# A change to a kernel

A Trainium2 kernel in raw Bass for eight cores. Each change is traced through the code before it is run; then its result is given, and at the end why.

## The inputs

From the reference program:

~~~python
kernel_name = 'mk_adj_preln_d1_adj_r2_ed9cec'
_drawn_inputs = setup_inputs
def setup_inputs(seed: int=0):
    np.random.seed(seed)
    _w = jnp.asarray
    def _rec_inputs():
        import jax
        import jax.numpy as jnp
        _gk = jax.random.key(seed)
        x = -0.0004039 + 1 * jax.random.normal(jax.random.fold_in(_gk, 1), (64, 128, 384), jnp.float32)
        _a = jax.random.bernoulli(jax.random.fold_in(_gk, 2), 0.015625, (64, 128, 128))
        _a = jnp.logical_or(_a, jnp.swapaxes(_a, -1, -2))
        _a = jnp.logical_or(_a, jnp.eye(128, dtype=bool))
        _af = _a.astype(jnp.float32)
        adj = _af
        return (x, adj)
    x, adj = _rec_inputs()
    def _L0_gnn_setup():
        import jax, jax.numpy as jnp
        import numpy as np
        B, S, H, L = (32, 256, 384, 2)
        def _layer_norm(z, a, b, eps=0.001):
            mu = jnp.mean(z, axis=-1, keepdims=True)
            sigma = jnp.std(z, axis=-1, keepdims=True, ddof=1)
            return (z - mu) / (sigma + eps) * a + b
        key = jax.random.key(seed)
        ks = jax.random.split(key, 6)
        hidden_state = jax.random.normal(ks[0], (B, S, H), dtype=jnp.float32)
        adjacency_matrix = (jax.random.uniform(ks[1], (B, S, S)) < 0.2).astype(jnp.float32)
        W_left = 0.05 * jax.random.normal(ks[2], (L, H, H), dtype=jnp.float32)
        W_right = 0.05 * jax.random.normal(ks[3], (L, H, H), dtype=jnp.float32)
        W_lin = 0.05 * jax.random.normal(ks[4], (L, H, H), dtype=jnp.float32)
        b_lin = jnp.zeros((L, H), dtype=jnp.float32)
        ln_a = jnp.ones((L, H), dtype=jnp.float32)
        ln_b = jnp.zeros((L, H), dtype=jnp.float32)
        return {'hidden_state': hidden_state, 'adjacency_matrix': adjacency_matrix, 'W_left': W_left, 'W_right': W_right, 'W_lin': W_lin, 'b_lin': b_lin, 'ln_a': ln_a, 'ln_b': ln_b}
    _L0_gnn_all = _L0_gnn_setup()
    _L0_gnn_in = {k: v for k, v in _L0_gnn_all.items() if k in ('W_left', 'W_right', 'W_lin', 'b_lin', 'ln_a', 'ln_b')}
    del _L0_gnn_all
    return {'x': x, 'adj': adj, 'L0_gnn_W_left': _L0_gnn_in['W_left'], 'L0_gnn_W_right': _L0_gnn_in['W_right'], 'L0_gnn_W_lin': _L0_gnn_in['W_lin'], 'L0_gnn_b_lin': _L0_gnn_in['b_lin'], 'L0_gnn_ln_a': _L0_gnn_in['ln_a'], 'L0_gnn_ln_b': _L0_gnn_in['ln_b']}
def setup_inputs(seed=0):
    import zlib
    import numpy as np
    out = dict(_drawn_inputs(seed))
    spreads = {'L0_gnn_b_lin': (0.0, 0.1), 'L0_gnn_ln_a': (1.0, 0.2), 'L0_gnn_ln_b': (0.0, 0.1)}
    factors = {}
    for name, (base, spread) in spreads.items():
        noise = np.random.default_rng([zlib.crc32(name.encode()), seed]).standard_normal(out[name].shape)
        drawn = base * np.exp(spread * noise) if base else spread * noise
        out[name] = jnp.asarray(drawn.astype(out[name].dtype))
    for name, factor in factors.items():
        out[name] = (out[name] * factor).astype(out[name].dtype)
    return out
~~~

## The kernel

This version passes the check below. Parts that the changes do not touch are left out, as marked.

~~~python
import concourse.bass as bass
from concourse import mybir
from contextlib import ExitStack
def adj_gnn_kernel(nc, x, adj, adj_turned, W_left, W_right, W_lin_turned, b_lin, ln_a, ln_b, out):
    f32 = mybir.dt.float32
    f32r = mybir.dt.float32r
    ALU = mybir.AluOpType
    ACT = mybir.ActivationFunctionType
    BATCHES, S, H = x.shape
    LAYERS = W_left.shape[0]
    GROUP = 4
    GROUPS = BATCHES // GROUP
    TURNS = LAYERS * GROUPS
    LAST = TURNS - 1
    PAIRS = GROUP // 2
    CH = H // 128
    COLS = GROUP * S
    HW = H + 2
    BLOCKS = 2 * CH
    INV_TEMPER = 1.0 / float(H) ** 0.5
    DDOF = (H / (H - 1.0)) ** 0.5
    EPS_LN, EPS_IN, EPS_SUM = 1e-3, 1e-5, 1e-10
    WARM = 9
    HI, LO = 0, 1
    PASSES = ((HI, HI), (HI, LO), (LO, HI))
    WEIGHTS_LAST = ((HI, HI), (LO, HI), (HI, LO))
    LEFT, RIGHT, LIN = range(3)
    WEIGHTS = ((0, LIN), (0, LEFT), (0, RIGHT), (1, LEFT), (1, RIGHT), (1, LIN))
    RAWS = 3
    def layer_of(t):
        return t // GROUPS
    def group_of(t):
        return t % GROUPS
    x_g = x.rearrange("(g b) s h -> g s b h", b=GROUP)
# ... lines 35 to 38 left out
    with ctx:
        def sb(name, shape, dt=f32):
            return ctx.enter_context(nc.sbuf_tensor(name, shape, dt))
        def sem(name):
            return ctx.enter_context(nc.semaphore(name))
        def sems(name, n):
            return [sem(f"{name}{i}") for i in range(n)]
        w_raw = sb("w_raw", [128, RAWS, CH, H])
        w = [sb(f"w{p}", [128, LAYERS, 3, CH, H], f32r) for p in (HI, LO)]
        bias_row = sb("bias_row", [128, LAYERS, H])
        bias_half = [sb(f"bias_half{p}", [128, H], f32r) for p in (HI, LO)]
        mean_of_rows = sb("mean_of_rows", [128, 128], f32r)
        a_row = sb("a_row", [128, H])
# ... lines 52 to 57 left out
        half_pow = sb("half_pow", [128, GROUP])
# ... lines 59 to 69 left out
        hT_full = sb("hT_full", [128, CH, COLS])
# ... lines 71 to 79 left out
        c_mv = sb("c_mv", [128, GROUP, 2])
        c_eps = sb("c_eps", [128, GROUP])
        c_std = sb("c_std", [128, GROUP])
        c_den = sb("c_den", [128, GROUP])
        c_inv = sb("c_inv", [128, GROUP])
        c_shift = sb("c_shift", [128, GROUP])
        bank = ctx.enter_context(nc.psum_tensor("bank", [128, 8, COLS], f32))
        TURN_BANK = 7
        def project_bank(k, first=0, end=GROUP):
            return bank[:, k % 3 + (3 if first else 0), 0:(end - first) * S]
        def blocks_done(t, k, first=0):
            return BLOCKS * (t + first // 2) + k + 1
        def linear_bank(t, b):
            if t == LAST:
                return bank[:, (TURN_BANK, 1, TURN_BANK, 3)[b]]
            return bank[:, 3 + b if t == 0 else 3 + b % 2]
        def units(t):
            return ((0, 2), (2, 3), (3, 4)) if t == LAST else ((0, 2), (2, 4))
        def unit_done(t, b):
            return PAIRS * t + [u + 1 for u, (first, end) in enumerate(units(t)) if first <= b < end][0]
        def score_bank(t, u):
            first, end = units(t)[u]
            return bank[:, (0, 0, 1)[u] if t == LAST else 5 + u, 0:(end - first) * 2 * S]
        LAST_CONTEXT = (2, 6, 4, 5)
        def context_bank(t, b):
            return bank[:, LAST_CONTEXT[b] if t == LAST else 3 + b]
        def x_turn_bank(g, b):
            return bank[:, (TURN_BANK, 0, 1, 2)[b] if g == 0 else TURN_BANK]
        def z_turn_bank(c):
            return bank[:, 4 if c == 1 else TURN_BANK]
# ... lines 110 to 112 left out
        raw_loaded = sems("raw_loaded", len(WEIGHTS))
        bias_loaded = sem("bias_loaded")
        vec_loaded = sem("vec_loaded")
        row_loaded = sem("row_loaded")
# ... lines 117 to 120 left out
        weight_hi = sems("weight_hi", len(WEIGHTS))
        weight_lo = sems("weight_lo", len(WEIGHTS))
# ... lines 123 to 150 left out
        context_mm = sem("context_mm")
        ctx_stats = sem("ctx_stats")
        ctx_moments = sem("ctx_moments")
        ctx_eps = sem("ctx_eps")
        ctx_std = sem("ctx_std")
        ctx_den = sem("ctx_den")
        ctx_inv = sem("ctx_inv")
        ctx_shift = sem("ctx_shift")
        ctx_normed_act = sem("ctx_normed_act")
        ctx_normed_dve = sem("ctx_normed_dve")
# ... lines 161 to 163 left out
        zturn_lo = sem("zturn_lo")
# ... lines 165 to 168 left out
        last_relu = sem("last_relu")
        last_done = sem("last_done")
        block = ctx.enter_context(nc.Block())
        VECS = 16 * 2
        ROWS = 16 * 3
        OUT_PARTS = ((out_done, 1, 0, 0, 2), (out_done, 2, 0, 2, 4), (out_done, 3, 1, 0, 2), (out_done, 4, 1, 2, 3),
                     (out_done, 5, 1, 3, 4))
        @block.sync
        def _(sp):
            def load_raw(n):
                layer, m = WEIGHTS[n]
                sp.dma_start(w_raw[:, n % RAWS], (W_left, W_right, W_lin_turned)[m][layer].rearrange(
                    "(c p) h -> p c h", p=128)).then_inc(raw_loaded[n], 16)
            def load_x0(b):
                sp.dma_start(x_in[0][:, b, :], x_g[0][:, b]).then_inc(x0_loaded[b], 16)
            def load_adj(g):
                sp.dma_start(adjT[:, g], adjT_g[g]).then_inc(adj_loaded[g], 16)
                sp.dma_start(adj_in[:, g], adj_g[g]).then_inc(adj_loaded[g], 16)
            def load_lin0(c):
                sp.dma_start(w_raw[:, 0, c], W_lin_turned[0][c * 128:(c + 1) * 128, :]).then_inc(lin0_loaded[c], 16)
            load_x0(0)
            load_x0(1)
            load_lin0(0)
            load_lin0(1)
            load_x0(2)
            load_lin0(2)
            load_x0(3)
            load_raw(1)
            load_raw(2)
            for b in range(GROUP):
                sp.dma_start(x_in[1][:, b, :], x_g[1][:, b]).then_inc(x1_loaded[b], 16)
                if b == 1:
                    sp.dma_start(bias_row[:, 0], b_lin[0:1, :].to_broadcast([128, H])).then_inc(bias_loaded, 16)
            load_adj(0)
            with nc.allow_non_contiguous_dma("a few hundred words, once"):
                sp.dma_start(a_col[:, :], ln_a[0].rearrange("(c p) -> p c", p=128)).then_inc(vec_loaded, 16)
                sp.dma_start(b_col[:, :], ln_b[0].rearrange("(c p) -> p c", p=128)).then_inc(vec_loaded, 16)
            load_adj(1)
            sp.dma_start(bias_row[:, 1], b_lin[1:2, :].to_broadcast([128, H])).then_inc(row_loaded, 16)
            sp.dma_start(a_row[:, :], ln_a[1:2, :].to_broadcast([128, H])).then_inc(row_loaded, 16)
            sp.dma_start(b_row[:, :], ln_b[1:2, :].to_broadcast([128, H])).then_inc(row_loaded, 16)
            for n in range(RAWS, len(WEIGHTS)):
                if n == RAWS:
                    for c in range(CH):
                        sp.wait_ge(lin0_lo[c], 1)
                else:
                    sp.wait_ge(weight_lo[n - RAWS], 1)
                load_raw(n)
            for done, count, g, first, end in OUT_PARTS:
                sp.wait_ge(done, count)
                sp.dma_start(out_g[g][:, first:end], z[g][:, first:end, :]).then_inc(out_stored, 16)
            sp.wait_ge(out_stored, 16 * len(OUT_PARTS))
        @block.tensor
        def _(pe):
            def warm(products):
                pe.wait_ge(const_ready, 1)
                for _ in range(products):
                    pe.matmul(bank[:, 3, 0:128], ident[:, :], ident[:, :], start=True, stop=True)
            def x_turn(g, b):
                pe.wait_ge(x_normed, GROUP * g + b + 1)
                if g:
                    pe.wait_ge(xturn_lo, GROUP + b if b else 1)
                for c in range(CH):
                    mm = pe.transpose(x_turn_bank(g, b)[:, c * 128:(c + 1) * 128],
                                      z[g][:, b, c * 128:(c + 1) * 128], ident[:, :])
                mm.then_inc(xturn_mm, 1)
# ... lines 235 to 247 left out
            def wait_hT(t, half, b=None):
                g = group_of(t)
                if layer_of(t) == 0:
                    pe.wait_ge((xturn_hi, xturn_lo)[half], GROUP * g + (GROUP if b is None else b + 1))
                else:
                    pe.wait_ge((zturn_hi, zturn_lo)[half], CH * (g + 1))
            def project(t, k, first=0, end=GROUP):
                layer, g = layer_of(t), group_of(t)
                m, c = divmod(k, CH)
                n = WEIGHTS.index((layer, m))
                if t == 0 and k < 3:
                    pe.wait_ge(xturn_lo, k + 2)
                elif first and k < 3:
                    pe.wait_ge(ctx_normed_dve, 2 * (t - 1) + k + 1)
                else:
                    pe.wait_ge(project_lo, blocks_done(t, k, first) - 3)
                i = 0
                for ws, hs in PASSES:
                    if k == 0 and hs == HI and ws == HI:
                        wait_hT(t, HI)
                    if k == 0 and hs == LO:
                        wait_hT(t, LO)
                    if c == 0 and ws == LO:
                        pe.wait_ge(weight_lo[n], 1)
                    if c == 0 and ws == HI and hs == HI:
                        pe.wait_ge(weight_hi[n], 1)
                    for o in range(CH):
                        mm = pe.matmul(project_bank(k, first, end), w[ws][:, layer, m, o, c * 128:(c + 1) * 128],
                                       hT[g][hs][:, o, first * S:end * S], start=(i == 0), stop=(i == 3 * CH - 1))
                        i += 1
                mm.then_inc(project_mm, 1)
            def linear(t, b, turn_within=None):
                layer, g = layer_of(t), group_of(t)
                n = WEIGHTS.index((layer, LIN))
                if t == LAST:
                    if b == 1:
                        pe.wait_ge(project_lo, blocks_done(t, 4))
                    elif b == 2:
                        pe.wait_ge(linear_full, GROUP * t + 1)
                    elif b == 3:
                        pe.wait_ge(project_lo, blocks_done(t, 3, 2))
                elif t > 0:
                    if b < 2:
                        pe.wait_ge(ctx_normed_act, 2 * (t - 1) + b + 1)
                        if b == 1 and layer_of(t - 1) == 0:
                            pe.wait_ge(zturn_full, CH * group_of(t - 1) + 2)
                    else:
                        pe.wait_ge(linear_full, GROUP * t + b - 1)
                own_bias = (t, b) == (LAST, GROUP - 1)
                if own_bias:
                    pe.wait_ge(const_base, 6)
                    pe.wait_ge(bias_hi, 1)
                    pe.wait_ge(bias_lo, 1)
                    for half in (HI, LO):
                        pe.matmul(linear_bank(t, b)[:, 0:H], mean_of_rows[:, :], bias_half[half][:, :],
                                  start=(half == HI), stop=False)
                i = 0
                for hs, ws in WEIGHTS_LAST if t == 0 else PASSES:
                    if i == 2 * CH and turn_within is not None:
                        x_turn(*turn_within)
                    if t == 0 and ws == HI:
                        wait_hT(t, hs, b)
                    if b == 0 and n != 0 and (hs, ws) != (LO, HI):
                        pe.wait_ge((weight_hi, weight_lo)[ws][n], 1)
                    for c in range(CH):
                        mm = pe.matmul(linear_bank(t, b)[:, 0:H], hT[g][hs][:, c, b * S:(b + 1) * S],
                                       w[ws][:, layer, LIN, c, :], start=(i == 0 and not own_bias),
                                       stop=(i == 3 * CH - 1))
                        i += 1
                mm.then_inc(linear_mm, 1)
            def first_linears():
                def product(b, hs, ws, c, start=False, stop=False):
                    return pe.matmul(linear_bank(0, b)[:, 0:H], hT[0][hs][:, c, b * S:(b + 1) * S],
                                     w[ws][:, 0, LIN, c, :], start=start, stop=stop)
                for c in range(CH):
                    pe.wait_ge(weight_hi[0], c + 1)
                    for b in range(2):
                        if c == 0:
# ... lines 326 to 340 left out
            def score_part(t, u, b, c):
                first = units(t)[u][0]
                for i, (hs, ns) in enumerate(PASSES):
                    mm = pe.matmul(score_bank(t, u)[:, (b - first) * 2 * S:(b - first + 1) * 2 * S],
                                   hT[group_of(t)][hs][:, c, b * S:(b + 1) * S],
                                   nT[ns][:, c, b, :, :].rearrange("p m i -> p (m i)"),
                                   start=(c == 0 and i == 0), stop=(c == CH - 1 and i == 2))
                return mm
# ... lines 349 to 375 left out
            def context(t, b):
                if t == LAST:
                    if b == 1:
                        pe.wait_ge(ctx_normed_dve, 2 * (t - 1) + GROUP)
                    else:
                        pe.wait_ge(project_lo, blocks_done(t, (5, 0, 4, 5)[b], b))
                else:
                    if b < 2:
                        pe.wait_ge(linear_full, GROUP * t + (b + 1 if t == 0 else b + 3))
                    else:
                        pe.wait_ge(score_sum, PAIRS * t + b - 1)
                for i, (es, ls) in enumerate(PASSES):
                    if i == 0:
                        pe.wait_ge(exp_hi, unit_done(t, b))
                        pe.wait_ge(linear_hi, GROUP * t + b + 1)
# ... lines 391 to 395 left out
                    mm = pe.matmul(context_bank(t, b)[:, 0:wide], expT[es][:, b, :], h_lin[ls][:, b, 0:wide],
                                   start=(i == 0), stop=(i == 2))
                mm.then_inc(context_mm, 1)
            warm(WARM)
            x_turn(0, 0)
# ... lines 401 to 453 left out
        def _(act):
            def weight(n):
                layer, m = WEIGHTS[n]
                act.wait_ge(raw_loaded[n], 16)
                act.activation(w[HI][:, layer, m], w_raw[:, n % RAWS], ACT.Copy).then_inc(weight_hi[n], 1)
            def first_linear_weight(c):
                act.wait_ge(lin0_loaded[c], 16)
                act.activation(w[HI][:, 0, LIN, c], w_raw[:, 0, c], ACT.Copy).then_inc(weight_hi[0], 1)
            def x_turn(g, b):
                act.wait_ge(xturn_mm, GROUP * g + b + 1)
                act.activation(hT[g][HI][:, :, b * S:(b + 1) * S],
                               x_turn_bank(g, b)[:, 0:H].rearrange("p (c s) -> p c s", c=CH),
                               ACT.Relu).then_inc(xturn_hi, 1)
            def x_normalise(b):
                act.wait_ge(x_shifted, b // 2 + 1)
                act.activation(z[1][:, b, :], x_in[1][:, b, :], ACT.Identity, bias=x_shift[:, b:b + 1],
                               scale=x_rstd[:, 1, b:b + 1]).then_inc(x_normed, 1)
            def z_turn(g, c):
                act.wait_ge(zturn_mm, CH * g + c + 1)
                act.activation(hT[g][HI][:, c, :], z_turn_bank(c), ACT.Relu, bias=b_col[:, c:c + 1],
                               scale=a_col[:, c:c + 1]).then_inc(zturn_hi, 1)
                if g:
                    act.wait_ge(zturn_lo, CH * (g - 1) + c + 1)
                act.activation(hT_full[:, c], z_turn_bank(c), ACT.Relu, bias=b_col[:, c:c + 1],
                               scale=a_col[:, c:c + 1]).then_inc(zturn_full, 1)
            def project(t, k, first=0, end=GROUP):
                m, c = divmod(k, CH)
                act.wait_ge(project_mm, blocks_done(t, k, first))
                act.activation(nT[HI][:, c, first:end, m, :],
                               project_bank(k, first, end).rearrange("p (b i) -> p b i", i=S),
                               ACT.Copy).then_inc(project_hi, 1)
            def linear(t, b):
                act.wait_ge(linear_full, GROUP * t + b + 1)
                act.activation(h_lin[HI][:, b, 0:H], lin_full[:, b, :], ACT.Copy).then_inc(linear_hi, 1)
            def linear_with_bias(t, b):
                act.wait_ge(linear_mm, GROUP * t + b + 1)
                act.activation(h_lin[HI][:, b, 0:H], linear_bank(t, b)[:, 0:H], ACT.Copy).then_inc(linear_hi, 1)
            def exponent(t, u):
                first, end = units(t)[u]
                act.wait_ge(score_sum, PAIRS * t + u + 1)
                act.activation(e_full[:, first:end], u_sum[:, first:end], ACT.Exp,
                               scale=INV_TEMPER).then_inc(score_exp, 1)
            def exponent_high(t, u):
                own = slice(*units(t)[u])
                act.wait_ge(exp_masked, PAIRS * t + u + 1)
                act.activation(expT[HI][:, own, :], em_full[:, own], ACT.Copy).then_inc(exp_hi, 1)
            def normalise(t, b):
                act.wait_ge(ctx_shift, t + 1)
                act.activation(z[group_of(t)][:, b, :], context_bank(t, b)[:, 0:H], ACT.Identity,
                               bias=c_shift[:, b:b + 1], scale=c_inv[:, b:b + 1]).then_inc(ctx_normed_act, 1)
            first_linear_weight(0)
            x_turn(0, 0)
# ... lines 506 to 532 left out
            for t in range(1, LAST):
# ... lines 534 to 554 left out
                exponent_high(t, 1)
                linear(t, 3)
                if t == 1:
                    act.wait_ge(row_loaded, ROWS)
                    act.activation(bias_half[HI][:, :], bias_row[:, LAYERS - 1, :], ACT.Copy).then_inc(bias_hi, 1)
            for k in range(BLOCKS):
                project(LAST, k, 0, 2)
            linear(LAST, 0)
            exponent(LAST, 0)
            linear(LAST, 1)
            exponent_high(LAST, 0)
            linear(LAST, 2)
            for k in range(BLOCKS):
                project(LAST, k, 2, 4)
            exponent(LAST, 1)
            exponent_high(LAST, 1)
            exponent(LAST, 2)
            exponent_high(LAST, 2)
            linear_with_bias(LAST, 3)
        @block.vector
        def _(dve):
            def weight(n):
                layer, m = WEIGHTS[n]
                dve.wait_ge(weight_hi[n], 1)
                dve.tensor_tensor(w[LO][:, layer, m], w_raw[:, n % RAWS], w[HI][:, layer, m].bitcast(f32),
                                  ALU.subtract).then_inc(weight_lo[n], 1)
            def first_linear_weight(c):
                dve.wait_ge(weight_hi[0], c + 1)
                dve.tensor_tensor(w[LO][:, 0, LIN, c], w_raw[:, 0, c], w[HI][:, 0, LIN, c].bitcast(f32),
                                  ALU.subtract).then_inc(lin0_lo[c], 1)
            def x_statistics(g, b):
                if g == 0:
                    dve.wait_ge(x0_loaded[b], 16)
                else:
                    dve.wait_ge(x1_loaded[b], 16)
                dve.bn_stats(x_bn[:, g, b, :], x_in[g][:, b, :]).then_inc(x_stats, 1)
            def x_moment(g, b):
                dve.wait_ge(x_stats, GROUP * g + b + 1)
                dve.bn_aggr(x_mv[:, g, b, :], x_bn[:, g, b, :]).then_inc(x_moments, 1)
            def x_epsilon(g, first, end):
                dve.wait_ge(x_moments, GROUP * g + end)
                dve.tensor_scalar(x_var[:, g, first:end], x_mv[:, g, first:end, 1], EPS_IN, None,
                                  ALU.add).then_inc(x_vareps, 1)
            def x_shift_of(first, end, done):
                own = slice(first, end)
                dve.wait_ge(x_scale, done)
                dve.scalar_tensor_tensor(out=x_shift[:, own], in0=x_mv[:, 1, own, 0], scalar=-1.0,
                                         in1=x_rstd[:, 1, own], op0=ALU.mult, op1=ALU.mult).then_inc(x_shifted, 1)
            def x_normalise(b):
                g = 0
                dve.wait_ge(x_scale, b + 1)
                dve.tensor_scalar(z[g][:, b, :], x_in[g][:, b, :], x_mv[:, g, b, 0:1], x_rstd[:, g, b:b + 1],
                                  ALU.subtract, ALU.mult).then_inc(x_normed, 1)
            def x_turn(g, b):
                dve.wait_ge(xturn_hi, GROUP * g + b + 1)
                own = slice(b * S, (b + 1) * S)
                dve.scalar_tensor_tensor(out=hT[g][LO][:, :, own],
                                         in0=x_turn_bank(g, b)[:, 0:H].rearrange("p (c s) -> p c s", c=CH), scalar=0.0,
                                         in1=hT[g][HI][:, :, own].bitcast(f32), op0=ALU.max,
                                         op1=ALU.subtract).then_inc(xturn_lo, 1)
            def z_turn(g, c):
                dve.wait_ge(zturn_hi, CH * g + c + 1)
                dve.wait_ge(zturn_full, CH * g + c + 1)
                dve.tensor_tensor(hT[g][LO][:, c, :], hT_full[:, c], hT[g][HI][:, c, :].bitcast(f32),
                                  ALU.subtract).then_inc(zturn_lo, 1)
            def project(t, k, first=0, end=GROUP):
                m, c = divmod(k, CH)
                dve.wait_ge(project_hi, blocks_done(t, k, first))
                dve.tensor_tensor(nT[LO][:, c, first:end, m, :],
                                  project_bank(k, first, end).rearrange("p (b i) -> p b i", i=S),
                                  nT[HI][:, c, first:end, m, :].bitcast(f32), ALU.subtract).then_inc(project_lo, 1)
            def linear_sum(t, b):
                dve.wait_ge(linear_mm, GROUP * t + b + 1)
                dve.tensor_tensor(lin_full[:, b, :], linear_bank(t, b)[:, 0:H], bias_row[:, layer_of(t), :],
                                  ALU.add).then_inc(linear_full, 1)
            def linear_low(t, b):
                dve.wait_ge(linear_hi, GROUP * t + b + 1)
                dve.tensor_tensor(h_lin[LO][:, b, 0:H], lin_full[:, b, :], h_lin[HI][:, b, 0:H].bitcast(f32),
                                  ALU.subtract).then_inc(linear_lo, 1)
            def linear_low_with_bias(t, b):
                dve.wait_ge(linear_hi, GROUP * t + b + 1)
                dve.tensor_tensor(h_lin[LO][:, b, 0:H], linear_bank(t, b)[:, 0:H], h_lin[HI][:, b, 0:H].bitcast(f32),
                                  ALU.subtract).then_inc(linear_lo, 1)
            def score_mask(t, u):
                g = group_of(t)
                first, end = units(t)[u]
                dve.wait_ge(score_mm, PAIRS * t + u + 1)
                if u == 0:
                    dve.wait_ge(const_ready, 3)
                    dve.wait_ge(mask_made, 3 * (g + 1))
                side = score_bank(t, u).rearrange("p (b m i) -> p b m i", m=2, i=128)
                dve.copy_predicated(out=side[:, :, 0, :], mask=tri[:, :].bitcast(mybir.dt.uint32).unsqueeze(1)
                                    .to_broadcast([128, end - first, 128]),
                                    data=side[:, :, 1, :]).then_inc(score_merged, 1)
            def score_add(t, u):
                first, end = units(t)[u]
                side = score_bank(t, u).rearrange("p (b m i) -> p b m i", m=2, i=128)
                dve.wait_ge(score_merged, PAIRS * t + u + 1)
                dve.tensor_tensor(u_sum[:, first:end], side[:, :, 0, :], mask[:, group_of(t), first:end],
                                  ALU.mult).then_inc(score_sum, 1)
            def exponent_mask(t, u):
                own = slice(*units(t)[u])
                dve.wait_ge(score_exp, PAIRS * t + u + 1)
                dve.tensor_tensor(em_full[:, own], e_full[:, own], adjT[:, group_of(t), own, :],
                                  ALU.mult).then_inc(exp_masked, 1)
            def exponent_low(t, u):
                own = slice(*units(t)[u])
                dve.wait_ge(exp_hi, PAIRS * t + u + 1)
                dve.tensor_tensor(expT[LO][:, own, :], em_full[:, own], expT[HI][:, own, :].bitcast(f32),
                                  ALU.subtract).then_inc(exp_lo, 1)
            def context_stats(t, b):
                dve.wait_ge(context_mm, GROUP * t + b + 1)
                dve.bn_stats(c_bn[:, b, :], context_bank(t, b)[:, 0:H]).then_inc(ctx_stats, 1)
            def context_moments(t, first, end):
                dve.wait_ge(context_mm, GROUP * t + end)
                if t == LAST:
                    for b in range(first, end):
                        dve.tensor_scalar(c_eps[:, b:b + 1], context_bank(t, b)[:, H:H + 1], EPS_SUM, EPS_LN,
                                          ALU.add, ALU.mult).then_inc(ctx_eps, 1)
                else:
                    dve.tensor_scalar(c_eps[:, first:end], bank[:, 3 + first:3 + end, H], EPS_SUM, EPS_LN,
                                      ALU.add, ALU.mult).then_inc(ctx_eps, end - first)
                dve.wait_ge(ctx_stats, GROUP * t + end)
                for b in range(first, end):
                    dve.bn_aggr(c_mv[:, b, :], c_bn[:, b, :]).then_inc(ctx_moments, 1)
            def context_scale(t, first, end, done):
                own = slice(first, end)
                dve.wait_ge(ctx_std, done)
                dve.wait_ge(ctx_eps, GROUP * t + end)
                dve.scalar_tensor_tensor(out=c_den[:, own], in0=c_std[:, own], scalar=DDOF, in1=c_eps[:, own],
                                         op0=ALU.mult, op1=ALU.add).then_inc(ctx_den, 1)
                dve.wait_ge(ctx_den, done)
                dve.reciprocal(c_inv[:, own], c_den[:, own]).then_inc(ctx_inv, 1)
            def context_shift(t, first, end, done):
                own = slice(first, end)
                dve.wait_ge(ctx_inv, done)
                dve.scalar_tensor_tensor(out=c_shift[:, own], in0=c_mv[:, own, 0], scalar=-1.0, in1=c_inv[:, own],
                                         op0=ALU.mult, op1=ALU.mult).then_inc(ctx_shift, 1)
            def normalise(t, b):
                dve.wait_ge(ctx_inv, t + 1)
                dve.tensor_scalar(z[group_of(t)][:, b, :], context_bank(t, b)[:, 0:H], c_mv[:, b, 0:1],
                                  c_inv[:, b:b + 1], ALU.subtract, ALU.mult).then_inc(ctx_normed_dve, 1)
            def scaled_before(t, b):
                return 2 * t + (GROUP - 2 if t == LAST else 0) + b
            def scale(t, b):
                dve.wait_ge(ctx_moments, GROUP * t + b + 1)
                dve.scalar_tensor_tensor(out=z[group_of(t)][:, b, :], in0=context_bank(t, b)[:, 0:H],
                                         scalar=c_mv[:, b, 0:1], in1=a_row[:, :], op0=ALU.subtract,
                                         op1=ALU.mult).then_inc(ctx_normed_dve, 1)
            def shift(t, b, done):
                dve.wait_ge(ctx_inv, done)
                dve.wait_ge(ctx_normed_dve, scaled_before(t, b) + 1)
                dve.scalar_tensor_tensor(out=z[group_of(t)][:, b, :], in0=z[group_of(t)][:, b, :],
                                         scalar=c_inv[:, b:b + 1], in1=b_row[:, :], op0=ALU.mult,
                                         op1=ALU.add).then_inc(out_shifted_dve, 1)
            def residual(t, first, end):
                g = group_of(t)
                dve.wait_ge(out_shifted_dve, GROUP * g + end)
                own = slice(first, end)
                dve.scalar_tensor_tensor(out=z[g][:, own, :], in0=z[g][:, own, :], scalar=0.0, in1=x_in[g][:, own, :],
                                         op0=ALU.max, op1=ALU.add).then_inc(out_done, 1)
            for b in range(2):
                x_statistics(0, b)
# ... lines 718 to 778 left out
            for t in range(1, LAST):
# ... lines 780 to 816 left out
                linear_low(t, 2)
                linear_low(t, 3)
                if t == 1:
                    dve.wait_ge(row_loaded, ROWS)
                    dve.wait_ge(bias_hi, 1)
                    dve.tensor_tensor(bias_half[LO][:, :], bias_row[:, LAYERS - 1, :],
                                      bias_half[HI][:, :].bitcast(f32), ALU.subtract).then_inc(bias_lo, 1)
            t = LAST
            project(t, 0, 0, 2)
            project(t, 1, 0, 2)
            context_stats(t - 1, 0)
            context_stats(t - 1, 1)
            context_moments(t - 1, 0, 2)
            project(t, 2, 0, 2)
            scale(t - 1, 0)
            scale(t - 1, 1)
            project(t, 3, 0, 2)
            context_scale(t - 1, 0, 2, 3)
            context_stats(t - 1, 2)
            context_stats(t - 1, 3)
            context_moments(t - 1, 2, 4)
            project(t, 4, 0, 2)
            shift(t - 1, 0, 3)
            scale(t - 1, 2)
            project(t, 5, 0, 2)
            scale(t - 1, 3)
            context_scale(t - 1, 2, 4, 4)
            shift(t - 1, 1, 3)
            linear_sum(t, 0)
            residual(t - 1, 0, 2)
            shift(t - 1, 2, 4)
            score_mask(t, 0)
            score_add(t, 0)
            linear_sum(t, 1)
            linear_low(t, 0)
            exponent_mask(t, 0)
            linear_low(t, 1)
            exponent_low(t, 0)
            linear_sum(t, 2)
            project(t, 0, 2, 4)
            linear_low(t, 2)
            shift(t - 1, 3, 4)
            project(t, 1, 2, 4)
            residual(t - 1, 2, 4)
            context_stats(t, 0)
            context_stats(t, 1)
            context_moments(t, 0, 2)
            project(t, 2, 2, 4)
            scale(t, 0)
            project(t, 3, 2, 4)
            scale(t, 1)
            context_scale(t, 0, 2, 5)
            project(t, 4, 2, 4)
            shift(t, 0, 5)
            project(t, 5, 2, 4)
            shift(t, 1, 5)
            residual(t, 0, 2)
            for u in (1, 2):
                score_mask(t, u)
                score_add(t, u)
                exponent_mask(t, u)
                exponent_low(t, u)
            linear_low_with_bias(t, 3)
            context_stats(t, 2)
            context_moments(t, 2, 3)
            scale(t, 2)
            context_stats(t, 3)
            context_moments(t, 3, 4)
            context_scale(t, 2, 3, 6)
            shift(t, 2, 6)
            scale(t, 3)
            residual(t, 2, 3)
            context_scale(t, 3, 4, 7)
            shift(t, 3, 7)
            residual(t, 3, 4)
        @block.gpsimd
        def _(pool):
            def setup():
                pool.memset(ident[:, :], 0.0).then_inc(const_base, 1)
                pool.wait_ge(const_base, 1)
                pool.affine_select(out=ident[:, :], in_=ident[:, :], compare_op=ALU.not_equal, fill=1.0,
                                   base=0, pattern=[[-1, 128]], channel_multiplier=1).then_inc(const_ready, 1)
                pool.memset(h_lin[HI][:, :, H:HW].bitcast(f32), 0.0).then_inc(const_base, 1)
                pool.memset(tri[:, :], 1.0).then_inc(const_base, 1)
                pool.memset(half_pow[:, :], 0.5).then_inc(const_base, 1)
                pool.memset(neg_half_pow[:, :], -0.5).then_inc(const_base, 1)
                pool.memset(mean_of_rows[:, :].bitcast(f32), 1.0 / 128).then_inc(const_base, 1)
                pool.wait_ge(const_base, 6)
                pool.memset(h_lin[HI][:, :, H:H + 1].bitcast(f32), 1.0).then_inc(const_ready, 1)
                pool.affine_select(out=tri[:, :], in_=tri[:, :], compare_op=ALU.is_ge, fill=0.0,
                                   base=-1, pattern=[[1, 128]], channel_multiplier=-1).then_inc(const_ready, 1)
            def first_linear_weight(c):
                pool.wait_ge(weight_hi[0], c + 1)
                pool.tensor_tensor(w[LO][:, 0, LIN, c], w_raw[:, 0, c], w[HI][:, 0, LIN, c].bitcast(f32),
                                   ALU.subtract).then_inc(lin0_lo[c], 1)
            def x_power(g, first, end, done):
                pool.wait_ge(x_vareps, done)
                pool.tensor_tensor(x_rstd[:, g, first:end], x_var[:, g, first:end],
                                   neg_half_pow[:, first:end], ALU.pow).then_inc(x_scale, 1)
            def context_std(t, first, end):
                pool.wait_ge(ctx_moments, GROUP * t + end)
                pool.tensor_tensor(c_std[:, first:end], c_mv[:, first:end, 1], half_pow[:, first:end],
                                   ALU.pow).then_inc(ctx_std, 1)
            def masks(g):
                pool.wait_ge(adj_loaded[g], 32)
                pool.affine_select(out=mask[:, g], in_=adjT[:, g], compare_op=ALU.is_ge, fill=0.0, base=0,
                                   pattern=[[0, GROUP], [-1, 128]], channel_multiplier=1).then_inc(mask_made, 1)
                if g:
                    pool.wait_ge(mask_made, 3 * g)
                pool.affine_select(out=mask_part[:, :, :], in_=adj_in[:, g], compare_op=ALU.is_ge, fill=0.0, base=-1,
                                   pattern=[[0, GROUP], [1, 128]], channel_multiplier=-1).then_inc(mask_made, 1)
                pool.wait_ge(mask_made, 3 * g + 2)
                pool.tensor_tensor(mask[:, g], mask[:, g], mask_part[:, :, :], ALU.add).then_inc(mask_made, 1)
            setup()
            x_power(0, 0, 1, 1)
            x_power(0, 1, 2, 2)
            first_linear_weight(1)
            x_power(0, 2, 3, 3)
            x_power(0, 3, 4, 4)
            x_power(1, 0, 2, 5)
            x_power(1, 2, 4, 6)
            masks(0)
            masks(1)
            for t in range(LAST - 1):
                context_std(t, 0, GROUP)
            context_std(LAST - 1, 0, 2)
            context_std(LAST - 1, 2, 4)
            context_std(LAST, 0, 2)
            context_std(LAST, 2, 3)
            context_std(LAST, 3, 4)
CORES = 8
_INS = ["x", "adj", "adj_turned", "L0_gnn_W_left", "L0_gnn_W_right", "L0_gnn_W_lin_turned", "L0_gnn_b_lin",
        "L0_gnn_ln_a", "L0_gnn_ln_b"]
_BY_BATCH = ("x", "adj", "adj_turned")
_OUT = ((64 // CORES, 128, 384), "float32")
def kernel(**inputs):
# ... lines 953 to 958 left out
    for name in _INS:
# ... lines 960 to 962 left out
        for core in range(CORES):
            arrays[core][f"in_{name}_dram"] = shares[core]
        args.append(nc.dram_tensor(f"in_{name}_dram", shares[0].shape, _mybir.dt.from_np(a.dtype),
                                   kind="ExternalInput").ap())
    args.append(nc.dram_tensor("out_0_dram", _OUT[0], _mybir.dt.from_np(_np.dtype(_OUT[1])), kind="ExternalOutput").ap())
# ... lines 968 to 971 left out
~~~

## The check

Each version is built for the chip and then run in the instruction-level simulator with its race detector on. The run must end, and the outputs must be finite and agree with the reference within bounds. A version can fail by a data race, a semaphore race, a deadlock, NaN or inf, wrong values, a read of memory that it has not written, or a refusal by the build. The simulator fills memory that was never written with NaN and refuses most reads of bytes that still belong to an earlier tile.

## Change 1, to the kernel above

~~~diff
--- before.py
+++ after.py
@@ -17,6 +17,7 @@
     COLS = GROUP * S
     HW = H + 2
     BLOCKS = 2 * CH
+    CENTRED = LAYERS - 1
     INV_TEMPER = 1.0 / float(H) ** 0.5
     DDOF = (H / (H - 1.0)) ** 0.5
     EPS_LN, EPS_IN, EPS_SUM = 1e-3, 1e-5, 1e-10
@@ -83,6 +84,13 @@
         c_den = sb("c_den", [128, GROUP])
         c_inv = sb("c_inv", [128, GROUP])
         c_shift = sb("c_shift", [128, GROUP])
+        c_square = sb("c_square", [128, GROUPS, GROUP])
+        c_root = sb("c_root", [128, GROUPS, GROUP])
+        w_bn = sb("w_bn", [128, CH, 6])
+        w_mv = sb("w_mv", [128, CH, 2])
+        w_neg = sb("w_neg", [128, CH])
+        bias_bn = sb("bias_bn", [128, 6])
+        bias_mv = sb("bias_mv", [128, 2])
         bank = ctx.enter_context(nc.psum_tensor("bank", [128, 8, COLS], f32))
         TURN_BANK = 7
         def project_bank(k, first=0, end=GROUP):
@@ -153,6 +161,13 @@
         ctx_moments = sem("ctx_moments")
         ctx_eps = sem("ctx_eps")
         ctx_std = sem("ctx_std")
+        ctx_square = sem("ctx_square")
+        centre_stats = sem("centre_stats")
+        centre_moments = sem("centre_moments")
+        centre_ready = sem("centre_ready")
+        bias_stats = sem("bias_stats")
+        bias_moments = sem("bias_moments")
+        bias_centred = sem("bias_centred")
         ctx_den = sem("ctx_den")
         ctx_inv = sem("ctx_inv")
         ctx_shift = sem("ctx_shift")
@@ -169,6 +184,8 @@
         last_relu = sem("last_relu")
         last_done = sem("last_done")
         block = ctx.enter_context(nc.Block())
+        def parts(n):
+            return CH if WEIGHTS[n] == (CENTRED, LIN) else 1
         VECS = 16 * 2
         ROWS = 16 * 3
         OUT_PARTS = ((out_done, 1, 0, 0, 2), (out_done, 2, 0, 2, 4), (out_done, 3, 1, 0, 2), (out_done, 4, 1, 2, 3),
@@ -308,7 +325,7 @@
                     if t == 0 and ws == HI:
                         wait_hT(t, hs, b)
                     if b == 0 and n != 0 and (hs, ws) != (LO, HI):
-                        pe.wait_ge((weight_hi, weight_lo)[ws][n], 1)
+                        pe.wait_ge((weight_hi, weight_lo)[ws][n], parts(n))
                     for c in range(CH):
                         mm = pe.matmul(linear_bank(t, b)[:, 0:H], hT[g][hs][:, c, b * S:(b + 1) * S],
                                        w[ws][:, layer, LIN, c, :], start=(i == 0 and not own_bias),
@@ -384,7 +401,7 @@
                         pe.wait_ge(linear_full, GROUP * t + (b + 1 if t == 0 else b + 3))
                     else:
                         pe.wait_ge(score_sum, PAIRS * t + b - 1)
-                for i, (es, ls) in enumerate(PASSES):
+                for i, (es, ls) in enumerate(WEIGHTS_LAST if (t, b) == (LAST, GROUP - 1) else PASSES):
                     if i == 0:
                         pe.wait_ge(exp_hi, unit_done(t, b))
                         pe.wait_ge(linear_hi, GROUP * t + b + 1)
@@ -455,6 +472,12 @@
             def weight(n):
                 layer, m = WEIGHTS[n]
                 act.wait_ge(raw_loaded[n], 16)
+                if (layer, m) == (CENTRED, LIN):
+                    act.wait_ge(centre_ready, 1)
+                    for c in range(CH):
+                        act.activation(w[HI][:, layer, m, c], w_raw[:, n % RAWS, c], ACT.Identity,
+                                       bias=w_neg[:, c:c + 1]).then_inc(weight_hi[n], 1)
+                    return
                 act.activation(w[HI][:, layer, m], w_raw[:, n % RAWS], ACT.Copy).then_inc(weight_hi[n], 1)
             def first_linear_weight(c):
                 act.wait_ge(lin0_loaded[c], 16)
@@ -488,6 +511,15 @@
             def linear_with_bias(t, b):
                 act.wait_ge(linear_mm, GROUP * t + b + 1)
                 act.activation(h_lin[HI][:, b, 0:H], linear_bank(t, b)[:, 0:H], ACT.Copy).then_inc(linear_hi, 1)
+            def context_square(t, b):
+                if t == LAST:
+                    act.wait_ge(ctx_square, b + 1)
+                else:
+                    act.wait_ge(zturn_lo, CH * GROUPS)
+                act.wait_ge(context_mm, GROUP * t + b + 1)
+                squares = hT_full.rearrange("p c s -> p (c s)")[:, b * H:(b + 1) * H]
+                act.activation(squares, context_bank(t, b)[:, 0:H], ACT.Square, scale=(H - 1.0) ** -0.5,
+                               accum_out=c_square[:, group_of(t), b:b + 1]).then_inc(ctx_square, 1)
             def exponent(t, u):
                 first, end = units(t)[u]
                 act.wait_ge(score_sum, PAIRS * t + u + 1)
@@ -555,10 +587,13 @@
                 exponent_high(t, 1)
                 linear(t, 3)
                 if t == 1:
-                    act.wait_ge(row_loaded, ROWS)
+                    act.wait_ge(bias_centred, 1)
                     act.activation(bias_half[HI][:, :], bias_row[:, LAYERS - 1, :], ACT.Copy).then_inc(bias_hi, 1)
             for k in range(BLOCKS):
                 project(LAST, k, 0, 2)
+                if k in (1, 3):
+                    context_square(LAST - 1, k - 1)
+                    context_square(LAST - 1, k)
             linear(LAST, 0)
             exponent(LAST, 0)
             linear(LAST, 1)
@@ -566,18 +601,47 @@
             linear(LAST, 2)
             for k in range(BLOCKS):
                 project(LAST, k, 2, 4)
+                if k == 1:
+                    context_square(LAST, 0)
+                    context_square(LAST, 1)
             exponent(LAST, 1)
             exponent_high(LAST, 1)
             exponent(LAST, 2)
             exponent_high(LAST, 2)
             linear_with_bias(LAST, 3)
+            context_square(LAST, 2)
+            context_square(LAST, 3)
         @block.vector
         def _(dve):
             def weight(n):
                 layer, m = WEIGHTS[n]
+                if (layer, m) == (CENTRED, LIN):
+                    for c in range(CH):
+                        dve.wait_ge(weight_hi[n], c + 1)
+                        dve.scalar_tensor_tensor(out=w[LO][:, layer, m, c], in0=w_raw[:, n % RAWS, c],
+                                                 scalar=w_neg[:, c:c + 1], in1=w[HI][:, layer, m, c].bitcast(f32),
+                                                 op0=ALU.add, op1=ALU.subtract).then_inc(weight_lo[n], 1)
+                    return
                 dve.wait_ge(weight_hi[n], 1)
                 dve.tensor_tensor(w[LO][:, layer, m], w_raw[:, n % RAWS], w[HI][:, layer, m].bitcast(f32),
                                   ALU.subtract).then_inc(weight_lo[n], 1)
+            def weight_centre(n):
+                dve.wait_ge(raw_loaded[n], 16)
+                for c in range(CH):
+                    dve.bn_stats(w_bn[:, c, :], w_raw[:, n % RAWS, c]).then_inc(centre_stats, 1)
+                for c in range(CH):
+                    dve.wait_ge(centre_stats, c + 1)
+                    dve.bn_aggr(w_mv[:, c, :], w_bn[:, c, :]).then_inc(centre_moments, 1)
+                dve.wait_ge(centre_moments, CH)
+                dve.tensor_scalar(w_neg[:, :], w_mv[:, :, 0], -1.0, None, ALU.mult).then_inc(centre_ready, 1)
+            def bias_centre():
+                own = bias_row[:, CENTRED, :]
+                dve.wait_ge(row_loaded, ROWS)
+                dve.bn_stats(bias_bn[:, :], own).then_inc(bias_stats, 1)
+                dve.wait_ge(bias_stats, 1)
+                dve.bn_aggr(bias_mv[:, :], bias_bn[:, :]).then_inc(bias_moments, 1)
+                dve.wait_ge(bias_moments, 1)
+                dve.tensor_scalar(own, own, bias_mv[:, 0:1], None, ALU.subtract).then_inc(bias_centred, 1)
             def first_linear_weight(c):
                 dve.wait_ge(weight_hi[0], c + 1)
                 dve.tensor_tensor(w[LO][:, 0, LIN, c], w_raw[:, 0, c], w[HI][:, 0, LIN, c].bitcast(f32),
@@ -665,7 +729,9 @@
             def context_stats(t, b):
                 dve.wait_ge(context_mm, GROUP * t + b + 1)
                 dve.bn_stats(c_bn[:, b, :], context_bank(t, b)[:, 0:H]).then_inc(ctx_stats, 1)
-            def context_moments(t, first, end):
+            def context_epsilon(t, first, end):
+                if layer_of(t) == CENTRED:
+                    dve.wait_ge(ctx_square, GROUP * group_of(t) + end)
                 dve.wait_ge(context_mm, GROUP * t + end)
                 if t == LAST:
                     for b in range(first, end):
@@ -674,6 +740,8 @@
                 else:
                     dve.tensor_scalar(c_eps[:, first:end], bank[:, 3 + first:3 + end, H], EPS_SUM, EPS_LN,
                                       ALU.add, ALU.mult).then_inc(ctx_eps, end - first)
+            def context_moments(t, first, end):
+                context_epsilon(t, first, end)
                 dve.wait_ge(ctx_stats, GROUP * t + end)
                 for b in range(first, end):
                     dve.bn_aggr(c_mv[:, b, :], c_bn[:, b, :]).then_inc(ctx_moments, 1)
@@ -681,8 +749,12 @@
                 own = slice(first, end)
                 dve.wait_ge(ctx_std, done)
                 dve.wait_ge(ctx_eps, GROUP * t + end)
-                dve.scalar_tensor_tensor(out=c_den[:, own], in0=c_std[:, own], scalar=DDOF, in1=c_eps[:, own],
-                                         op0=ALU.mult, op1=ALU.add).then_inc(ctx_den, 1)
+                if layer_of(t) == CENTRED:
+                    dve.tensor_tensor(c_den[:, own], c_root[:, group_of(t), own], c_eps[:, own],
+                                      ALU.add).then_inc(ctx_den, 1)
+                else:
+                    dve.scalar_tensor_tensor(out=c_den[:, own], in0=c_std[:, own], scalar=DDOF,
+                                             in1=c_eps[:, own], op0=ALU.mult, op1=ALU.add).then_inc(ctx_den, 1)
                 dve.wait_ge(ctx_den, done)
                 dve.reciprocal(c_inv[:, own], c_den[:, own]).then_inc(ctx_inv, 1)
             def context_shift(t, first, end, done):
@@ -697,10 +769,9 @@
             def scaled_before(t, b):
                 return 2 * t + (GROUP - 2 if t == LAST else 0) + b
             def scale(t, b):
-                dve.wait_ge(ctx_moments, GROUP * t + b + 1)
-                dve.scalar_tensor_tensor(out=z[group_of(t)][:, b, :], in0=context_bank(t, b)[:, 0:H],
-                                         scalar=c_mv[:, b, 0:1], in1=a_row[:, :], op0=ALU.subtract,
-                                         op1=ALU.mult).then_inc(ctx_normed_dve, 1)
+                dve.wait_ge(ctx_square, GROUP * group_of(t) + b + 1)
+                dve.tensor_tensor(z[group_of(t)][:, b, :], context_bank(t, b)[:, 0:H], a_row[:, :],
+                                  ALU.mult).then_inc(ctx_normed_dve, 1)
             def shift(t, b, done):
                 dve.wait_ge(ctx_inv, done)
                 dve.wait_ge(ctx_normed_dve, scaled_before(t, b) + 1)
@@ -817,73 +888,69 @@
                 linear_low(t, 2)
                 linear_low(t, 3)
                 if t == 1:
-                    dve.wait_ge(row_loaded, ROWS)
+                    bias_centre()
+                    weight_centre(len(WEIGHTS) - 1)
                     dve.wait_ge(bias_hi, 1)
                     dve.tensor_tensor(bias_half[LO][:, :], bias_row[:, LAYERS - 1, :],
                                       bias_half[HI][:, :].bitcast(f32), ALU.subtract).then_inc(bias_lo, 1)
             t = LAST
             project(t, 0, 0, 2)
             project(t, 1, 0, 2)
-            context_stats(t - 1, 0)
-            context_stats(t - 1, 1)
-            context_moments(t - 1, 0, 2)
-            project(t, 2, 0, 2)
+            context_epsilon(t - 1, 0, 2)
             scale(t - 1, 0)
             scale(t - 1, 1)
+            project(t, 2, 0, 2)
+            context_scale(t - 1, 0, 2, 3)
+            shift(t - 1, 0, 3)
             project(t, 3, 0, 2)
-            context_scale(t - 1, 0, 2, 3)
-            context_stats(t - 1, 2)
-            context_stats(t - 1, 3)
-            context_moments(t - 1, 2, 4)
+            shift(t - 1, 1, 3)
+            context_epsilon(t - 1, 2, 4)
+            scale(t - 1, 2)
             project(t, 4, 0, 2)
-            shift(t - 1, 0, 3)
-            scale(t - 1, 2)
+            scale(t - 1, 3)
+            residual(t - 1, 0, 2)
             project(t, 5, 0, 2)
-            scale(t - 1, 3)
             context_scale(t - 1, 2, 4, 4)
-            shift(t - 1, 1, 3)
+            shift(t - 1, 2, 4)
             linear_sum(t, 0)
-            residual(t - 1, 0, 2)
-            shift(t - 1, 2, 4)
+            shift(t - 1, 3, 4)
             score_mask(t, 0)
             score_add(t, 0)
+            linear_low(t, 0)
             linear_sum(t, 1)
-            linear_low(t, 0)
             exponent_mask(t, 0)
+            residual(t - 1, 2, 4)
+            exponent_low(t, 0)
             linear_low(t, 1)
-            exponent_low(t, 0)
             linear_sum(t, 2)
             project(t, 0, 2, 4)
             linear_low(t, 2)
-            shift(t - 1, 3, 4)
             project(t, 1, 2, 4)
-            residual(t - 1, 2, 4)
-            context_stats(t, 0)
-            context_stats(t, 1)
-            context_moments(t, 0, 2)
+            context_epsilon(t, 0, 2)
+            scale(t, 0)
+            scale(t, 1)
             project(t, 2, 2, 4)
-            scale(t, 0)
             project(t, 3, 2, 4)
-            scale(t, 1)
             context_scale(t, 0, 2, 5)
+            shift(t, 0, 5)
             project(t, 4, 2, 4)
-            shift(t, 0, 5)
+            shift(t, 1, 5)
             project(t, 5, 2, 4)
-            shift(t, 1, 5)
+            score_mask(t, 1)
+            score_add(t, 1)
             residual(t, 0, 2)
-            for u in (1, 2):
-                score_mask(t, u)
-                score_add(t, u)
-                exponent_mask(t, u)
-                exponent_low(t, u)
+            exponent_mask(t, 1)
+            score_mask(t, 2)
+            score_add(t, 2)
+            exponent_low(t, 1)
+            exponent_mask(t, 2)
+            exponent_low(t, 2)
             linear_low_with_bias(t, 3)
-            context_stats(t, 2)
-            context_moments(t, 2, 3)
+            context_epsilon(t, 2, 3)
             scale(t, 2)
-            context_stats(t, 3)
-            context_moments(t, 3, 4)
             context_scale(t, 2, 3, 6)
             shift(t, 2, 6)
+            context_epsilon(t, 3, 4)
             scale(t, 3)
             residual(t, 2, 3)
             context_scale(t, 3, 4, 7)
@@ -914,6 +981,11 @@
                 pool.tensor_tensor(x_rstd[:, g, first:end], x_var[:, g, first:end],
                                    neg_half_pow[:, first:end], ALU.pow).then_inc(x_scale, 1)
             def context_std(t, first, end):
+                if layer_of(t) == CENTRED:
+                    pool.wait_ge(ctx_square, GROUP * group_of(t) + end)
+                    pool.tensor_tensor(c_root[:, group_of(t), first:end], c_square[:, group_of(t), first:end],
+                                       half_pow[:, first:end], ALU.pow).then_inc(ctx_std, 1)
+                    return
                 pool.wait_ge(ctx_moments, GROUP * t + end)
                 pool.tensor_tensor(c_std[:, first:end], c_mv[:, first:end, 1], half_pow[:, first:end],
                                    ALU.pow).then_inc(ctx_std, 1)
~~~

### Trace

1. Hunks in order.
- CENTRED = 1.
- New SBUF: c_square, c_root [128,2,4], w_bn, w_mv, w_neg, bias_bn, bias_mv. New semaphores: ctx_square, centre_*, bias_*.
- parts(n): 3 for n=5, else 1. linear waits on parts(n).
- context(LAST,3) takes its passes in the order WEIGHTS_LAST.
- ACT weight(5) becomes three Identity activations with bias w_neg.
- ACT context_square: reads a context bank, writes hT_full and c_square.
- ACT bias_half waits on bias_centred. The squares are placed in the last turn's two project loops and at the end.
- DVE weight(5) per chunk, weight_centre, bias_centre. context_epsilon is split out, and context_scale and scale are rewritten.
- DVE last turn is reordered without statistics for turns 2 and 3.
- Pool context_std reads c_square for layer 1.

2. Sizes. Eight batches per core give GROUPS 2, TURNS 4, LAST 3, CH 3, H 384, COLS 512; turns 2 and 3 are layer 1. The new SBUF is 32+32+72+24+12+24+8 = 204 bytes per partition, which is small. Seven semaphores are added.

3. Arithmetic. `w_raw` holds W_lin_turned with the input row on the partition and 384 output columns free. `w_mv[:, c, 0]` is each row's mean over outputs, and `w_neg` is its negative. With the bias centred too, every h_lin row has mean zero, so every context row does. `ACT.Square, scale=(H - 1.0) ** -0.5` with the accumulator gives sum(ctx²)/383, the ddof=1 variance times the softmax sum squared. Its half power plus c_eps replaces `c_std*DDOF + c_eps`. Scale may drop the mean for the same reason. Scores use nT and hT, not h_lin. The values agree up to rounding.

4. weight(5). Do HI and LO agree? ACT computes raw+w_neg into f32r; DVE computes (raw+w_neg)−HI, the same sum in fp32. The Trainium skill gives the ACT affine as one fused multiply-add, so the sum is rounded once. w_neg is ordered to ACT by `centre_ready`, and to DVE through weight_hi. weight_hi[5] and weight_lo[5] each reach 3; PE waits for parts(5)=3. Slot 5%3=2 is never reloaded, because the sync loop ends at n=5.

5. Does ACT's wait on centre_ready close a cycle? weight_centre stands after `linear_low(t, 3)` in turn 1, and that needs ACT's `linear(1,3)`. An ACT call weight(5) placed before linear(1,3) would hang. The call stands in left-out lines (506-532 or 534-554); a call in turn 2 is safe. PE first needs w[..,1,LIN] in linear(2,0), so turn 2 is possible. The printed lines do not decide this; it stays an open risk.

6. bias_centre. DVE waits for row_loaded 48, then bn_stats, a wait, bn_aggr, a wait, and the in-place subtract. ACT waits for bias_centred and writes bias_half[HI]; DVE then does `dve.wait_ge(bias_hi, 1)`, so DVE's later linear_sum(2,·) reads of bias_row are ordered behind the subtract through ACT. At the end of turn 1, ACT needs only bias_centred, issued by DVE before its wait on bias_hi. No cycle.

7. ctx_square counts. Turn 2 gives 1..4, turn 3 gives 5..8, all from ACT in order. Waits: epsilon(2,0,2) 2, epsilon(2,2,4) 4, epsilon(3,0,2) 6, (3,2,3) 7, (3,3,4) 8; scale 4·group+b+1. All match.

8. hT_full as scratch. b*384 to (b+1)*384 ends at 1536 = 3·512. DVE's reads of it are the z_turn subtractions; turn 2's squares wait for zturn_lo 6, which is all of both groups. Turn 3's slot b waits for ctx_square b+1, which is turn 2's write of the same slot. Closed.

9. PSUM. Turn 2 contexts lie in banks 3-6. ACT squares bank 3 and bank 4, then DVE reads bank[:,3:5] only after ctx_square 2; banks 5 and 6 after 4. ACT's read and DVE's read never share a bank unordered. PE's next writes: project(3,0,2,4) in bank 3 waits for ctx_normed_dve 5 = scale(2,0), k=1 waits for 6, k=2 for 7; each scale itself waited for the ACT square, so PE follows both readers. The epsilon read of banks 3 and 4 precedes both scales in VectorE's queue, which the Trainium skill calls strict FIFO. context(3,1) in bank 6 waits for 8. Turn 3 contexts use banks 2, 6, 4, 5; each DVE read waits on the matching square.

10. Small buffers. c_root is per group, so Pool's turn-3 write cannot meet DVE's turn-2 read. ctx_std goes 1, 2 (turns 0, 1), 3, 4, then 5, 6, 7, as the `done` arguments say. ctx_eps reaches 10, 12, 14, 15, 16, meeting 4t+end. ctx_inv 3..7 matches the shifts. z is scaled with counts 5..8 and 9..12, as scaled_before+1 asks. Shifts reach 2 before residual(2,0,2), 4 before (2,2,4), 6 before (3,0,2), then 7 and 8. out_done keeps its order.

11. Deadlock in the last turn, first half. ACT: project 0, 1, squares 0, 1, project 2, 3, squares 2, 3. DVE: project 0, 1, epsilon and scales, project 2. PE's project k=3 and k=4 need project_lo of k=0 and k=1 only, which come before. Pool's context_std(2,0,2) needs ctx_square 2 only. DVE already needed these contexts at the same points in the old order, so nothing is newly demanded of PE there.

12. Middle. linear_low(3,0) waits for linear_hi 13; ACT's linear(3,0) needs linear_full 13, issued by DVE before. ACT then runs exponent 0 (score_sum 7), linear 1 (linear_full 14, issued before DVE's exponent_mask), exponent_high 0 (exp_masked 7), linear 2. DVE's linear_low(1) follows exponent_low(0), and both are met. In the second half ACT waits for contexts 0 and 1 after project 1; DVE waits there too before project 2.

13. Tail. `score_mask(t, 2)` now precedes `exponent_low(t, 1)`. Could PE need exp_lo 8 before score_mm 9? Only if context(3,2) precedes the unit 2 scores. That order is left out; printed lines show no such cycle. ACT exponent_high(1) needs exp_masked 8, issued before score_mask 2, so ACT does not stall.

14. context(3,3) pass order. HI·HI, LO·HI, HI·LO. The waits inside are partly left out. Keyed by half they hold. Keyed by i, the old second pass had to wait for linear_lo 16; DVE issues that after exponent_low(3,2), so expT[LO] is also complete. h_lin[LO] has only columns 0:H filled, so if `wide` follows ls, column H ends at pass two without stop; the Trainium skill says last_mm has no observable effect on hardware. Both HI passes still add to column H.

15. Operand rules. scale takes one PSUM input and one SBUF row; accum_out is a [128,1] slice; Pool's pow touches SBUF only. All SBUF pairs start at partition 0.

16. Weighing. No printed line gives a fault. The riskiest new access is ACT's square beside DVE's read of the same bank, closed by `dve.wait_ge(ctx_square, GROUP * group_of(t) + end)`. The unseen position of weight(5), and to a lesser degree PE's score order, leave a deadlock as the alternative. The forecast is a pass.

Verdict before the run: it passes the check (chance of passing: 73 in 100).

### Result

The version passed the check. It also gave the right result on a Trainium2 chip.

## Why change 1 passed

A near version failed with a data race:

~~~text
PsumBankConflict: PSUM bank conflict (core 0): DVE READ(bank) and the earlier Activation READ(bank) both use PSUM bank 3, partitions 0-31, and nothing orders them: the earlier instruction is Activation instruction #84 and engine DVE is only synchronized with Activation instructions through #83.
Prior Instruction I-1157 : ACT Activation wait:S[context_mm]>=9 out=[dt.float32@hT_full_set:[[1536, 128], [1, 384]], dt.float32@c_square_set:[[8, 128], [1, 1]]] in=[dt.float32@bank_set+1536:[[4096, 128], [1, 384]], 0, 0.0510976130307596, 0] func=ActivationFunctionType.Square  update:S[ctx_square]++1
[cut]
~~~

From that version to this one:

~~~diff
--- before.py
+++ after.py
@@ -731,4 +731,6 @@
                 dve.bn_stats(c_bn[:, b, :], context_bank(t, b)[:, 0:H]).then_inc(ctx_stats, 1)
             def context_epsilon(t, first, end):
+                if layer_of(t) == CENTRED:
+                    dve.wait_ge(ctx_square, GROUP * group_of(t) + end)
                 dve.wait_ge(context_mm, GROUP * t + end)
                 if t == LAST:
@@ -768,5 +770,5 @@
                 return 2 * t + (GROUP - 2 if t == LAST else 0) + b
             def scale(t, b):
-                dve.wait_ge(context_mm, GROUP * t + b + 1)
+                dve.wait_ge(ctx_square, GROUP * group_of(t) + b + 1)
                 dve.tensor_tensor(z[group_of(t)][:, b, :], context_bank(t, b)[:, 0:H], a_row[:, :],
                                   ALU.mult).then_inc(ctx_normed_dve, 1)
@@ -947,8 +949,8 @@
             context_epsilon(t, 2, 3)
             scale(t, 2)
+            context_scale(t, 2, 3, 6)
+            shift(t, 2, 6)
             context_epsilon(t, 3, 4)
-            context_scale(t, 2, 3, 6)
             scale(t, 3)
-            shift(t, 2, 6)
             residual(t, 2, 3)
             context_scale(t, 3, 4, 7)
~~~

It holds because DVE waits for ACT's square before it reads the same PSUM bank. The closest place is turn 2. `context_square(LAST - 1, 0)` on ACT reads bank 3 and may start at context_mm 9, while `context_epsilon(t - 1, 0, 2)` on DVE reads banks 3 and 4 once context_mm is 10. context_mm comes from PE and orders neither reader behind the other. The line that does is `dve.wait_ge(ctx_square, GROUP * group_of(t) + end)`, here 2.

The near version lacked it, and its scale waited on `context_mm` too. The third hunk only reorders DVE's tail of turn 3, after the reported turn 2 read. Its message names an Activation read waiting on `S[context_mm]>=9`, func Square, against a DVE read of bank 3. The part of the message shown does not name the DVE instruction; likely it is the epsilon `tensor_scalar`, the first such read in DVE's order.

The rule comes from the message and from the Trainium skill's PSUM page: two engines may not use one bank and quadrant unordered, two reads included. The page's measured collisions mostly gave readers wrong data.

Every scale follows its own epsilon in DVE's program, so the wait inside scale looks redundant here (not run alone). The kernel before the change had no printed ACT call that reads these turns' contexts in PSUM; the printed readers of them were all on DVE, in `context_stats`, `context_moments` and `scale`.

The trace in hindsight. The forecast was right. Step 9 decided it: the DVE reads after ctx_square 2 and 4, and PE's overwrite after ctx_normed_dve 5, 6, 7. Step 16 named the very line that the near version lacked.

The recounts hold: 204 bytes, seven semaphores, ctx_eps 10, 12, 14, 15, 16, ctx_inv 3 to 7, scaled counts 5 to 12.

Step 5 rested on the left-out place of ACT's `weight(5)`, step 13 on PE's left-out score order, and step 14 on left-out lines of context, with guesses about how they are keyed. The pass settles that none of them deadlocks, races or gives wrong values in the simulator; the run on the chip also gave the right result.

To carry over. When work moves to a second engine that reads a PSUM bank and quadrant another engine also reads, check that something orders one reader behind the other, such as a wait on the other's own semaphore. A shared wait on the producing matmul orders neither of them.
